# Final layer spread over four 32-partition quadrants, with its evacuation, staging buffer and output store reshaped to match

A Trainium2 kernel in raw Bass, reviewed for correctness before it was run.

## The reference

~~~python
import numpy as np
import jax
import jax.numpy as jnp
def _softmax(x, axis=-1):
    return jax.nn.softmax(x, axis=axis)
def _gelu(x):
    return jax.nn.gelu(x, approximate=True)
def _silu(x):
    return jax.nn.silu(x)
def _sigmoid(x):
    return jax.nn.sigmoid(x)
def _layernorm(x, axis=-1, eps=1e-05):
    m = jnp.mean(x, axis=axis, keepdims=True)
    v = jnp.var(x, axis=axis, keepdims=True)
    return (x - m) / jnp.sqrt(v + eps)
def _scatter_add(tgt, idx, src, axis=0):
    return tgt.at[idx].add(src)
def _segment_sum(src, seg, n):
    return jax.ops.segment_sum(src, seg, n)
kernel_name = 'mk_dlrm_tower_d1_rec_r8_cec4bd'
def setup_inputs(seed: int=0):
    np.random.seed(seed)
    _w = jnp.asarray
    def _rec_inputs():
        import jax
        import jax.numpy as jnp
        _tk = jax.random.key(seed)
        dense_ctx = jax.random.normal(jax.random.fold_in(_tk, 190), (2048, 16), jnp.float32)
        ids = jnp.stack([jax.random.randint(jax.random.fold_in(_tk, 200 + f), (2048,), 0, v, jnp.int32) for f, v in enumerate([1000, 12500, 1000, 1000, 1250, 12500, 125000, 1000, 1250, 12500, 1000, 1000, 1250, 1000, 12500, 12500, 1000, 1000, 12500, 1000, 1000, 1000, 1000, 1000, 1000, 12500, 12500, 12500, 1000, 1000, 1000, 1000])], axis=1)
        tbl_0 = 0.05 * jax.random.normal(jax.random.fold_in(_tk, 500 + 0), (1000, 128), jnp.float32)
        tbl_1 = 0.05 * jax.random.normal(jax.random.fold_in(_tk, 500 + 1), (12500, 128), jnp.float32)
        tbl_2 = 0.05 * jax.random.normal(jax.random.fold_in(_tk, 500 + 2), (1000, 128), jnp.float32)
        tbl_3 = 0.05 * jax.random.normal(jax.random.fold_in(_tk, 500 + 3), (1000, 128), jnp.float32)
        tbl_4 = 0.05 * jax.random.normal(jax.random.fold_in(_tk, 500 + 4), (1250, 128), jnp.float32)
        tbl_5 = 0.05 * jax.random.normal(jax.random.fold_in(_tk, 500 + 5), (12500, 128), jnp.float32)
        tbl_6 = 0.05 * jax.random.normal(jax.random.fold_in(_tk, 500 + 6), (125000, 128), jnp.float32)
        tbl_7 = 0.05 * jax.random.normal(jax.random.fold_in(_tk, 500 + 7), (1000, 128), jnp.float32)
        tbl_8 = 0.05 * jax.random.normal(jax.random.fold_in(_tk, 500 + 8), (1250, 128), jnp.float32)
        tbl_9 = 0.05 * jax.random.normal(jax.random.fold_in(_tk, 500 + 9), (12500, 128), jnp.float32)
        tbl_10 = 0.05 * jax.random.normal(jax.random.fold_in(_tk, 500 + 10), (1000, 128), jnp.float32)
        tbl_11 = 0.05 * jax.random.normal(jax.random.fold_in(_tk, 500 + 11), (1000, 128), jnp.float32)
        tbl_12 = 0.05 * jax.random.normal(jax.random.fold_in(_tk, 500 + 12), (1250, 128), jnp.float32)
        tbl_13 = 0.05 * jax.random.normal(jax.random.fold_in(_tk, 500 + 13), (1000, 128), jnp.float32)
        tbl_14 = 0.05 * jax.random.normal(jax.random.fold_in(_tk, 500 + 14), (12500, 128), jnp.float32)
        tbl_15 = 0.05 * jax.random.normal(jax.random.fold_in(_tk, 500 + 15), (12500, 128), jnp.float32)
        tbl_16 = 0.05 * jax.random.normal(jax.random.fold_in(_tk, 500 + 16), (1000, 128), jnp.float32)
        tbl_17 = 0.05 * jax.random.normal(jax.random.fold_in(_tk, 500 + 17), (1000, 128), jnp.float32)
        tbl_18 = 0.05 * jax.random.normal(jax.random.fold_in(_tk, 500 + 18), (12500, 128), jnp.float32)
        tbl_19 = 0.05 * jax.random.normal(jax.random.fold_in(_tk, 500 + 19), (1000, 128), jnp.float32)
        tbl_20 = 0.05 * jax.random.normal(jax.random.fold_in(_tk, 500 + 20), (1000, 128), jnp.float32)
        tbl_21 = 0.05 * jax.random.normal(jax.random.fold_in(_tk, 500 + 21), (1000, 128), jnp.float32)
        tbl_22 = 0.05 * jax.random.normal(jax.random.fold_in(_tk, 500 + 22), (1000, 128), jnp.float32)
        tbl_23 = 0.05 * jax.random.normal(jax.random.fold_in(_tk, 500 + 23), (1000, 128), jnp.float32)
        tbl_24 = 0.05 * jax.random.normal(jax.random.fold_in(_tk, 500 + 24), (1000, 128), jnp.float32)
        tbl_25 = 0.05 * jax.random.normal(jax.random.fold_in(_tk, 500 + 25), (12500, 128), jnp.float32)
        tbl_26 = 0.05 * jax.random.normal(jax.random.fold_in(_tk, 500 + 26), (12500, 128), jnp.float32)
        tbl_27 = 0.05 * jax.random.normal(jax.random.fold_in(_tk, 500 + 27), (12500, 128), jnp.float32)
        tbl_28 = 0.05 * jax.random.normal(jax.random.fold_in(_tk, 500 + 28), (1000, 128), jnp.float32)
        tbl_29 = 0.05 * jax.random.normal(jax.random.fold_in(_tk, 500 + 29), (1000, 128), jnp.float32)
        tbl_30 = 0.05 * jax.random.normal(jax.random.fold_in(_tk, 500 + 30), (1000, 128), jnp.float32)
        tbl_31 = 0.05 * jax.random.normal(jax.random.fold_in(_tk, 500 + 31), (1000, 128), jnp.float32)
        _rk = jax.random.fold_in(_tk, 7)
        W_top1 = 0.0441942 * jax.random.normal(jax.random.fold_in(_tk, 801), (512, 512), jnp.float32)
        W_top2 = 0.0441942 * jax.random.normal(jax.random.fold_in(_tk, 802), (512, 256), jnp.float32)
        W_top3 = 0.0625 * jax.random.normal(jax.random.fold_in(_tk, 803), (256, 1), jnp.float32)
        b_top1 = jnp.zeros((512,), jnp.float32)
        b_top2 = jnp.zeros((256,), jnp.float32)
        return (dense_ctx, ids, tbl_0, tbl_1, tbl_2, tbl_3, tbl_4, tbl_5, tbl_6, tbl_7, tbl_8, tbl_9, tbl_10, tbl_11, tbl_12, tbl_13, tbl_14, tbl_15, tbl_16, tbl_17, tbl_18, tbl_19, tbl_20, tbl_21, tbl_22, tbl_23, tbl_24, tbl_25, tbl_26, tbl_27, tbl_28, tbl_29, tbl_30, tbl_31, W_top1, b_top1, W_top2, b_top2, W_top3)
    dense_ctx, ids, tbl_0, tbl_1, tbl_2, tbl_3, tbl_4, tbl_5, tbl_6, tbl_7, tbl_8, tbl_9, tbl_10, tbl_11, tbl_12, tbl_13, tbl_14, tbl_15, tbl_16, tbl_17, tbl_18, tbl_19, tbl_20, tbl_21, tbl_22, tbl_23, tbl_24, tbl_25, tbl_26, tbl_27, tbl_28, tbl_29, tbl_30, tbl_31, W_top1, b_top1, W_top2, b_top2, W_top3 = _rec_inputs()
    def _L0_rec_setup():
        import jax, jax.numpy as jnp
        import numpy as np
        B, F, D = (2048, 32, 128)
        key = jax.random.key(seed)
        inputs = jax.random.normal(key, (B, F, D), dtype=jnp.float32)
        return {'inputs': inputs}
    _L0_rec_all = _L0_rec_setup()
    _L0_rec_in = {k: v for k, v in _L0_rec_all.items() if k in ()}
    del _L0_rec_all
    return {'dense_ctx': dense_ctx, 'ids': ids, 'tbl_0': tbl_0, 'tbl_1': tbl_1, 'tbl_2': tbl_2, 'tbl_3': tbl_3, 'tbl_4': tbl_4, 'tbl_5': tbl_5, 'tbl_6': tbl_6, 'tbl_7': tbl_7, 'tbl_8': tbl_8, 'tbl_9': tbl_9, 'tbl_10': tbl_10, 'tbl_11': tbl_11, 'tbl_12': tbl_12, 'tbl_13': tbl_13, 'tbl_14': tbl_14, 'tbl_15': tbl_15, 'tbl_16': tbl_16, 'tbl_17': tbl_17, 'tbl_18': tbl_18, 'tbl_19': tbl_19, 'tbl_20': tbl_20, 'tbl_21': tbl_21, 'tbl_22': tbl_22, 'tbl_23': tbl_23, 'tbl_24': tbl_24, 'tbl_25': tbl_25, 'tbl_26': tbl_26, 'tbl_27': tbl_27, 'tbl_28': tbl_28, 'tbl_29': tbl_29, 'tbl_30': tbl_30, 'tbl_31': tbl_31, 'W_top1': W_top1, 'b_top1': b_top1, 'W_top2': W_top2, 'b_top2': b_top2, 'W_top3': W_top3}
def reference(dense_ctx, ids, tbl_0, tbl_1, tbl_2, tbl_3, tbl_4, tbl_5, tbl_6, tbl_7, tbl_8, tbl_9, tbl_10, tbl_11, tbl_12, tbl_13, tbl_14, tbl_15, tbl_16, tbl_17, tbl_18, tbl_19, tbl_20, tbl_21, tbl_22, tbl_23, tbl_24, tbl_25, tbl_26, tbl_27, tbl_28, tbl_29, tbl_30, tbl_31, W_top1, b_top1, W_top2, b_top2, W_top3):
    import jax
    import jax.numpy as jnp
    def _L0_rec_ref(inputs):
        import jax, jax.numpy as jnp
        import numpy as np
        B, F, D = (2048, 32, 128)
        dot_products = jnp.einsum('bfd,bgd->bfg', inputs, inputs)
        num_feas = inputs.shape[1]
        iu, ju = jnp.triu_indices(num_feas, k=1)
        return dot_products[:, iu, ju]
    e = jnp.stack([tbl_0[ids[:, 0]], tbl_1[ids[:, 1]], tbl_2[ids[:, 2]], tbl_3[ids[:, 3]], tbl_4[ids[:, 4]], tbl_5[ids[:, 5]], tbl_6[ids[:, 6]], tbl_7[ids[:, 7]], tbl_8[ids[:, 8]], tbl_9[ids[:, 9]], tbl_10[ids[:, 10]], tbl_11[ids[:, 11]], tbl_12[ids[:, 12]], tbl_13[ids[:, 13]], tbl_14[ids[:, 14]], tbl_15[ids[:, 15]], tbl_16[ids[:, 16]], tbl_17[ids[:, 17]], tbl_18[ids[:, 18]], tbl_19[ids[:, 19]], tbl_20[ids[:, 20]], tbl_21[ids[:, 21]], tbl_22[ids[:, 22]], tbl_23[ids[:, 23]], tbl_24[ids[:, 24]], tbl_25[ids[:, 25]], tbl_26[ids[:, 26]], tbl_27[ids[:, 27]], tbl_28[ids[:, 28]], tbl_29[ids[:, 29]], tbl_30[ids[:, 30]], tbl_31[ids[:, 31]]], axis=1)
    z = _L0_rec_ref(e)
    z = z.reshape(z.shape[0], -1)
    h = jnp.concatenate([z, dense_ctx], axis=1)
    h = jnp.maximum(h @ W_top1 + b_top1, 0.0)
    h = jnp.maximum(h @ W_top2 + b_top2, 0.0)
    y = h @ W_top3
    return y
_drawn_inputs = setup_inputs
def setup_inputs(seed=0):
    import zlib
    import numpy as np
    out = dict(_drawn_inputs(seed))
    spreads = {'b_top1': (0.0, 0.1), 'b_top2': (0.0, 0.1)}
    factors = {}
    for name, (base, spread) in spreads.items():
        noise = np.random.default_rng([zlib.crc32(name.encode()), seed]).standard_normal(out[name].shape)
        drawn = base * np.exp(spread * noise) if base else spread * noise
        out[name] = jnp.asarray(drawn.astype(out[name].dtype))
    for name, factor in factors.items():
        out[name] = (out[name] * factor).astype(out[name].dtype)
    return out
~~~

## The kernel before

This version passed the check below.

~~~python
from contextlib import ExitStack
import concourse.bass as bass
from concourse import mybir
F32 = mybir.dt.float32
F32R = mybir.dt.float32r
I32 = mybir.dt.int32
ALU = mybir.AluOpType
ACT = mybir.ActivationFunctionType
P = 128
N_FEAT = 32
N_DENSE = 16
HALF = N_FEAT // 2
N_SEL = 12
SEL_ROWS = 1000
SEL_K = 8
SEL_P = SEL_ROWS // SEL_K
SEL_P16 = SEL_P // 16 * 16
K_HALF = SEL_K // 2
N_GATH = N_FEAT - N_SEL
CHUNK = 4
CHUNKS = [(c, min(CHUNK, N_GATH - c)) for c in range(0, N_GATH, CHUNK)]
NC = len(CHUNKS)
PAIR = 2 * P
UNITS = N_SEL // 2
UNIT_SLOTS = 2
HALF_SLOTS = 3
RAW_SLOTS = 4
def feature_slots(shapes):
    small = [f for f in range(N_FEAT) if shapes[f][0] == SEL_ROWS]
    selected = small[:N_SEL]
    return selected, [f for f in range(N_FEAT) if f not in selected]
def weight_rows(slots):
    def pair(a, b):
        i, j = sorted((slots[a], slots[b]))
        return i * N_FEAT - i * (i + 1) // 2 + j - i - 1
    n_pairs = N_FEAT * (N_FEAT - 1) // 2
    rows = []
    for g in range(HALF):
        for f in range(N_FEAT):
            h = f - HALF
            if f < HALF:
                rows.append(pair(f, g + HALF))
            elif h < g:
                rows.append(pair(f, g + HALF))
            elif h > g:
                rows.append(pair(g, h))
            else:
                rows.append(n_pairs + g)
    return rows
def dlrm_tower(nc, dense, ids, ids_selected, tables_selected, tables_gathered,
               w1, b1, w2, b2, w3, identity, row_numbers, upper_mask, out):
    n_samples = ids.shape[0]
    n_tiles = n_samples // P
    n_pairs = n_tiles // 2
    last = n_pairs - 1
    h1_n, h2_n = w2.shape
    K1, K2, K3 = w1.shape[0] // P, h1_n // P, h2_n // P
    assert n_pairs >= 3 and (K1, K2, K3) == (4, 4, 2) and NC == 5 and UNITS == 6 and n_pairs >= 4
    with ExitStack() as ctx:
        def sb(name, shape, dt=F32):
            return ctx.enter_context(nc.sbuf_tensor(name, shape, dt))
        def psum(name, shape, dt=F32):
            return ctx.enter_context(nc.psum_tensor(name, shape, dt))
        def sem(name):
            return ctx.enter_context(nc.semaphore(name))
        rows_T = sb("rows_T", [P, 2, P, N_FEAT])
        table_hi = sb("table_hi", [P, N_SEL, SEL_K, P], F32R)
        table_lo = sb("table_lo", [P, N_SEL, SEL_K, P], F32R)
        gathered = sb("gathered", [P, 2, N_GATH, P])
        onehot = sb("onehot", [P, HALF_SLOTS, K_HALF, 2, PAIR], F32R)
        id_rows = sb("id_rows", [P, UNIT_SLOTS, 2, PAIR], I32)
        tile_ids = sb("tile_ids", [P, n_tiles, N_GATH], I32)
        dense_sb = sb("dense_sb", [P, n_tiles, N_DENSE])
        ident = sb("ident", [P, P])
        row_no = sb("row_no", [P, SEL_K])
        mask = sb("mask", [P, HALF, HALF], I32)
        pairs = sb("pairs", [P, 2, N_FEAT, N_FEAT])
        w1_sb = sb("w1_sb", [P, K1, h1_n])
        w2_sb = sb("w2_sb", [P, K2, h2_n])
        vectors = sb("vectors", [P, K2 + 2 * K3])
        b1_sb, b2_sb, w3_sb = vectors[:, 0:K2], vectors[:, K2:K2 + K3], vectors[:, K2 + K3:]
        x0 = sb("x0", [P, K1, PAIR])
        x1 = sb("x1", [P, K2, PAIR])
        x2 = x0[:, 0:K3, :]
        y_sb = x1[0:1, 0, :]
        raw_slots = [pairs[:, 0, :, :].rearrange("p g f -> p (g f)"),
                     pairs[:, 1, :, :].rearrange("p g f -> p (g f)"),
                     x0[:, :, :].rearrange("p k s -> p (k s)"),
                     x1[:, :, :].rearrange("p k s -> p (k s)")]
        def raw(f):
            return raw_slots[f % RAW_SLOTS]
        sel_ps = psum("sel_ps", [P, 2, 2, PAIR])
        gram_ps = psum("gram_ps", [P, 4 * 16 * N_FEAT])
        work_ps = psum("work_ps", [P, 2, CHUNK, P])
        chunk_bank = [0, 1, 1, 0, 0, 1, 0, 1, 0, 1]
        pairs_bank = [0, 1]
        def layer_ps(bank, n):
            return work_ps[:, bank, 2 * n:2 * n + 2, :].rearrange("p a s -> p (a s)")
        def doubles():
            return gram_ps[:, :].rearrange("p (s a g) -> p s a g", a=2, g=N_FEAT)
        def singles(t):
            return gram_ps[:, t * P * N_FEAT // 4:(t + 1) * P * N_FEAT // 4].rearrange("p (s g) -> p s g", g=N_FEAT)
        row_no_in = sem("row_no_in")
        ident_in = sem("ident_in")
        consts_in = sem("consts_in")
        weights_in = sem("weights_in")
        table_in = [sem(f"table_in{f}") for f in range(N_SEL)]
        id_row_in = [sem(f"id_row_in{s}") for s in range(UNIT_SLOTS)]
        first_ids_in = sem("first_ids_in")
        tile_ids_in = sem("tile_ids_in")
        chunk_in = [[sem(f"chunk_in{b}_{c}") for c in range(NC)] for b in range(2)]
        hi_ready = sem("hi_ready")
        table_ready = sem("table_ready")
        onehot_ready = sem("onehot_ready")
        onehot_used = sem("onehot_used")
        sel_moved = sem("sel_moved")
        chunk_turned = sem("chunk_turned")
        chunk_moved = sem("chunk_moved")
        gram_done = sem("gram_done")
        gram_read = sem("gram_read")
        pairs_merged = sem("pairs_merged")
        pairs_ready = sem("pairs_ready")
        x0_done = sem("x0_done")
        x0_ready = sem("x0_ready")
        x1_done = sem("x1_done")
        x1_ready = sem("x1_ready")
        x2_done = sem("x2_done")
        x2_ready = sem("x2_ready")
        y_done = sem("y_done")
        y_ready = sem("y_ready")
        out_stored = sem("out_stored")
        def at(i, o, per_pair, more=0):
            return i * per_pair + (o * per_pair + more)
        def known_first(i, o):
            return isinstance(i, int) and i + o == 0
        block = ctx.enter_context(nc.Block())
        @block.sync
        def _(sp):
            def load_id_rows(i, o, u):
                slot = u % UNIT_SLOTS
                if u >= UNIT_SLOTS:
                    sp.wait_ge(onehot_ready, at(i, o, 2 * UNITS, 2 * (u - UNIT_SLOTS + 1)))
                elif not known_first(i, o):
                    sp.wait_ge(onehot_ready, at(i, o - 1, 2 * UNITS, 2 * (u + UNITS - UNIT_SLOTS + 1)))
                rows = ids_selected[2 * u:2 * u + 2, bass.ds(at(i, o, PAIR), PAIR)]
                sp.dma_start(id_rows[:, slot, :, :], rows.unsqueeze(0).broadcast_to([P, 2, PAIR])
                             ).then_inc(id_row_in[slot], 16)
            def load_table(f):
                if f >= RAW_SLOTS:
                    sp.wait_ge(table_ready, f - RAW_SLOTS + 1)
                sp.dma_start(raw(f)[0:SEL_P16, :], tables_selected[f, 0:SEL_P16, :]).then_inc(table_in[f], 16)
                sp.dma_start(raw(f)[SEL_P16:SEL_P, :], tables_selected[f, SEL_P16:SEL_P, :]
                             ).then_inc(table_in[f], 16)
            sp.dma_start(row_no[:, :], row_numbers).then_inc(row_no_in, 16)
            load_id_rows(0, 0, 0)
            load_table(0)
            load_table(1)
            load_id_rows(0, 0, 1)
            load_table(2)
            sp.dma_start(ident[:, :], identity).then_inc(ident_in, 16)
            load_table(3)
            for u in range(2, UNITS):
                load_table(2 * u)
                load_table(2 * u + 1)
                load_id_rows(0, 0, u)
            sp.dma_start(mask[:, :, :], upper_mask).then_inc(consts_in, 16)
            for q in range(4):
                sp.dma_start(dense_sb[32 * q:32 * q + 32, :, :],
                             dense.rearrange("(t s q) k -> q s t k", s=P // 4, q=4)[q]).then_inc(consts_in, 16)
            for src, dst in ((w1.rearrange("(k p) n -> p k n", p=P), w1_sb[:, :, :]),
                             (w2.rearrange("(k p) n -> p k n", p=P), w2_sb[:, :, :]),
                             (w3, w3_sb[:, :]), (b1, b1_sb[:, :]), (b2, b2_sb[:, :])):
                sp.dma_start(dst, src).then_inc(weights_in, 16)
            with sp.Fori(0, n_pairs - 1) as i:
                for u in range(UNITS):
                    load_id_rows(i, 1, u)
            sp.wait_ge(out_stored, n_pairs * 16)
        @block.gpsimd
        def _(pool):
            for p in range(n_pairs):
                for t in range(2):
                    if p == 0 and t == 0:
                        pool.wait_ge(first_ids_in, 16)
                    elif p == 0:
                        pool.wait_ge(tile_ids_in, 16)
                    for c, (first, n) in enumerate(CHUNKS):
                        if p > 0:
                            pool.wait_ge(chunk_turned, 2 * NC * (p - 1) + NC * t + c + 1)
                        pool.nop(nofuse=True)
                        for g in range(first, first + n):
                            slot_id = tile_ids[:, 2 * p + t, g:g + 1]
                            nc.gpsimd.indirect_dma_start(
                                gathered[:, t, g, :], None, tables_gathered[g],
                                bass.IndirectOffsetOnAxis(ap=slot_id, axis=0)).then_inc(chunk_in[t][c], 16)
        @block.tensor
        def _(pe):
            def turn(i, o, cc, bank=None):
                t, c = divmod(cc, NC)
                first, n = CHUNKS[c]
                pe.wait_ge(chunk_in[t][c], at(i, o, 16 * n, 16 * n))
                first_pair = known_first(i, o)
                if bank is not None:
                    pe.wait_ge(chunk_moved, at(i, o, 2 * NC, cc))
                elif cc == 1 and not first_pair:
                    pe.wait_ge(sel_moved, at(i, o, UNITS, 2))
                elif cc in (3, 5) and not first_pair:
                    pe.wait_ge(x0_ready, at(i, o - 1, 2, 1 if cc == 3 else 2))
                elif cc in (6, 7) and not first_pair:
                    pe.wait_ge(x1_ready, at(i, o - 1, 2, cc - 5))
                elif cc >= 2:
                    earlier = max(b for b in range(cc) if chunk_bank[b] == chunk_bank[cc])
                    pe.wait_ge(chunk_moved, at(i, o, 2 * NC, earlier + 1))
                for g in range(n):
                    last_op = nc.tensor.transpose(work_ps[:, chunk_bank[cc] if bank is None else bank, g, :], gathered[:, t, first + g, :],
                                                  ident[:, :])
                last_op.then_inc(chunk_turned, 1)
            def select(i, o, u):
                for h in range(2):
                    pe.wait_ge(onehot_ready, at(i, o, 2 * UNITS, 2 * u + h + 1))
                    if h == 0 and u >= 2:
                        pe.wait_ge(sel_moved, at(i, o, UNITS, u - 1))
                    elif h == 0 and not known_first(i, o):
                        pe.wait_ge(sel_moved, at(i, o - 1, UNITS, UNITS + u - 1))
                    for e in range(2):
                        for kk in range(K_HALF):
                            k = h * K_HALF + kk
                            for part in (table_hi, table_lo):
                                last_op = nc.tensor.matmul(sel_ps[:, u % 2, e, :], part[0:SEL_P, 2 * u + e, k, :],
                                                           onehot[0:SEL_P, (2 * u + h) % HALF_SLOTS, kk, e, :],
                                                           start=(e == 0 and k == 0 and part is table_hi),
                                                           stop=(e == 1 and k == SEL_K - 1 and part is table_lo))
                    last_op.then_inc(onehot_used, 1)
            def gram_waits(i, o, t):
                pe.wait_ge(chunk_moved, at(i, o, 2 * NC, NC * (t + 1)))
                pe.wait_ge(sel_moved, at(i, o, UNITS, UNITS))
                if not (known_first(i, o) and t == 0):
                    pe.wait_ge(gram_read, at(i, o, 2, t))
            def gram_part(t, first, n):
                for s in range(first, first + n):
                    for j in range(2):
                        rows = rows_T[:, t, 4 * s + 2 * j:4 * s + 2 * j + 2, :].rearrange("p a g -> p (a g)")
                        last_op = nc.tensor.matmul(gram_ps[64 * j:64 * j + 64, 64 * s:64 * s + 64], rows, rows,
                                                   start=True, stop=True)
                return last_op
            def gram_singles(t):
                for s in range(P // 4):
                    for j in range(4):
                        rows = rows_T[:, t, 4 * s + j, :]
                        last_op = nc.tensor.matmul(singles(t)[32 * j:32 * j + 32, s, :], rows, rows,
                                                   start=True, stop=True)
                last_op.then_inc(gram_done, 1)
            def turn_pairs(i, o, t, bank):
                pe.wait_ge(pairs_ready, at(i, o, 2, t + 1))
                for k in range(K1):
                    g = HALF + k * (P // N_FEAT)
                    last_op = nc.tensor.transpose(
                        work_ps[:, bank, k, :],
                        pairs[:, t, g:g + P // N_FEAT, :].rearrange("p g f -> p (g f)"), ident[:, :])
                last_op.then_inc(x0_done, 1)
            def layer3(i, o, bank=1):
                pe.wait_ge(x2_ready, at(i, o, 1, 1))
                for k in range(K3):
                    last_op = nc.tensor.matmul(layer_ps(bank, 0)[0:1, :], w3_sb[:, k:k + 1], x2[:, k, :],
                                               start=(k == 0), stop=(k == K3 - 1))
                last_op.then_inc(y_done, 1)
            def layer1(i, o, m):
                for n in range(2):
                    for k in range(K1):
                        first = (2 * m + n) * P
                        last_op = nc.tensor.matmul(layer_ps(m, n), w1_sb[:, k, first:first + P],
                                                   x0[:, k, :], start=(k == 0), stop=(k == K1 - 1))
                last_op.then_inc(x1_done, 1)
            def layer2(i, o):
                pe.wait_ge(x1_ready, at(i, o, 2, 2))
                for n in range(K3):
                    for k in range(K2):
                        last_op = nc.tensor.matmul(layer_ps(0, n), w2_sb[:, k, n * P:(n + 1) * P],
                                                   x1[:, k, :], start=(k == 0), stop=(k == K2 - 1))
                last_op.then_inc(x2_done, 1)
            def to_first_gram(i, o):
                turn(i, o, 0)
                select(i, o, 2)
                turn(i, o, 1)
                pe.wait_ge(chunk_moved, at(i, o, 2 * NC, 1))
                turn_pairs(i, o - 1, 0, pairs_bank[0])
                select(i, o, 3)
                turn(i, o, 2)
                turn(i, o, 3)
                select(i, o, 4)
                pe.wait_ge(chunk_moved, at(i, o, 2 * NC, 3))
                turn_pairs(i, o - 1, 1, pairs_bank[1])
                turn(i, o, 4)
                select(i, o, 5)
                turn(i, o, 5)
                for m in range(2):
                    pe.wait_ge(chunk_moved, at(i, o, 2 * NC, 5 + m))
                    layer1(i, o - 1, m)
                gram_waits(i, o, 0)
                gram_part(0, 0, 32).then_inc(gram_done, 1)
                turn(i, o, 6)
                turn(i, o, 7)
            for u in range(UNITS):
                pe.wait_ge(table_ready, 2 * u + 2)
                select(0, 0, u)
                if u == 1:
                    pe.wait_ge(ident_in, 16)
                for cc in ((), (0,), (1, 2), (3, 4), (5,), (6, 7))[u]:
                    turn(0, 0, cc)
            gram_waits(0, 0, 0)
            gram_part(0, 0, P // 4).then_inc(gram_done, 1)
            select(0, 1, 0)
            turn(0, 0, 8)
            turn(0, 0, 9)
            select(0, 1, 1)
            gram_waits(0, 0, 1)
            gram_part(1, 0, P // 4).then_inc(gram_done, 1)
            pe.wait_ge(weights_in, 80)
            with pe.Fori(0, n_pairs - 2) as i:
                to_first_gram(i, 1)
                select(i, 2, 0)
                turn(i, 1, 8)
                turn(i, 1, 9)
                select(i, 2, 1)
                pe.wait_ge(chunk_moved, at(i, 1, 2 * NC, 9))
                layer2(i, 0)
                gram_waits(i, 1, 1)
                gram_part(1, 0, 32).then_inc(gram_done, 1)
                layer3(i, 0)
            def layer1_tile(t):
                pe.wait_ge(x0_ready, 2 * last + t + 1)
                for n in range(K2):
                    for k in range(K1):
                        last_op = nc.tensor.matmul(work_ps[:, 1 - t, n, :], w1_sb[:, k, n * P:(n + 1) * P],
                                                   x0[:, k, t * P:(t + 1) * P],
                                                   start=(k == 0), stop=(k == K1 - 1))
                last_op.then_inc(x1_done, 1)
            def layer2_tile(t):
                pe.wait_ge(x1_ready, 2 * last + t + 1)
                for n in range(K3):
                    for k in range(K2):
                        last_op = nc.tensor.matmul(work_ps[:, 1 - t, n, :], w2_sb[:, k, n * P:(n + 1) * P],
                                                   x1[:, k, t * P:(t + 1) * P],
                                                   start=(k == 0), stop=(k == K2 - 1))
                last_op.then_inc(x2_done, 1)
            def layer3_tile(t):
                pe.wait_ge(x2_ready, last + t + 1)
                for k in range(K3):
                    last_op = nc.tensor.matmul(work_ps[0:1, 1 - t, K3, :], w3_sb[:, k:k + 1],
                                               x2[:, k, t * P:(t + 1) * P],
                                               start=(k == 0), stop=(k == K3 - 1))
                last_op.then_inc(y_done, 1)
            to_first_gram(0, last)
            pe.wait_ge(chunk_moved, 2 * NC * last + 7)
            layer2(0, last - 1)
            turn(0, last, 8, 1)
            layer3(0, last - 1, 0)
            turn(0, last, 9, 1)
            pe.wait_ge(y_ready, last)
            turn_pairs(0, last, 0, 0)
            gram_waits(0, last, 1)
            gram_singles(1)
            layer1_tile(0)
            turn_pairs(0, last, 1, 0)
            layer1_tile(1)
            layer2_tile(0)
            layer2_tile(1)
            layer3_tile(0)
            layer3_tile(1)
        @block.scalar
        def _(act):
            def move_chunk(i, o, cc, bank=None):
                t, c = divmod(cc, NC)
                first, n = CHUNKS[c]
                act.wait_ge(chunk_turned, at(i, o, 2 * NC, cc + 1))
                nc.scalar.activation(
                    rows_T[:, t, :, N_SEL + first:N_SEL + first + n],
                    work_ps[:, chunk_bank[cc] if bank is None else bank, 0:n, :].rearrange("p f s -> p s f"), ACT.Copy).then_inc(chunk_moved, 1)
            def move_unit(i, o, u):
                if u == 0 and not known_first(i, o):
                    act.wait_ge(gram_done, at(i, o, 2))
                act.wait_ge(onehot_used, at(i, o, 2 * UNITS, 2 * u + 2))
                nc.scalar.activation(rows_T[:, :, :, 2 * u:2 * u + 2].rearrange("p t s e -> p (t s) e"),
                                     sel_ps[:, u % 2, :, :].rearrange("p e s -> p s e"), ACT.Copy
                                     ).then_inc(sel_moved, 1)
            def move_x0(i, o, t, bank):
                act.wait_ge(x0_done, at(i, o, 2, t + 1))
                nc.scalar.activation(
                    x0[:, :, t * P:(t + 1) * P].rearrange("p k (s q) -> p k q s", q=4),
                    work_ps[:, bank, :, :].rearrange("p k (q s) -> p k q s", q=4), ACT.Copy).then_inc(x0_ready, 1)
            def move_x1(i, o, m):
                act.wait_ge(x1_done, at(i, o, 2, m + 1))
                if m == 0 and not known_first(i, o):
                    act.wait_ge(out_stored, at(i, o, 16))
                for n in range(2 * m, 2 * m + 2):
                    last_op = nc.scalar.activation(x1[:, n, :], layer_ps(m, n % 2), ACT.Relu,
                                                   bias=b1_sb[:, n:n + 1])
                last_op.then_inc(x1_ready, 1)
            def move_x2(i, o):
                act.wait_ge(x2_done, at(i, o, 1, 1))
                for n in range(K3):
                    last_op = nc.scalar.activation(x2[:, n, :], layer_ps(0, n), ACT.Relu,
                                                   bias=b2_sb[:, n:n + 1])
                last_op.then_inc(x2_ready, 1)
            def move_y(i, o, bank=1):
                act.wait_ge(y_done, at(i, o, 1, 1))
                nc.scalar.activation(y_sb[:, :], layer_ps(bank, 0)[0:1, :], ACT.Copy).then_inc(y_ready, 1)
                act.wait_ge(y_ready, at(i, o, 1, 1))
                act.dma_start(out[:, bass.ds(at(i, o, PAIR), PAIR)], y_sb[:, :]).then_inc(out_stored, 16)
            def to_first_gram(i, o):
                move_chunk(i, o, 0)
                move_unit(i, o, 2)
                move_chunk(i, o, 1)
                move_x0(i, o - 1, 0, pairs_bank[0])
                move_unit(i, o, 3)
                move_chunk(i, o, 2)
                move_chunk(i, o, 3)
                move_unit(i, o, 4)
                move_x0(i, o - 1, 1, pairs_bank[1])
                move_chunk(i, o, 4)
                move_unit(i, o, 5)
                move_chunk(i, o, 5)
                move_x1(i, o - 1, 0)
                move_x1(i, o - 1, 1)
            def step_and_next(i, o):
                to_first_gram(i, o)
                for cc in range(6, 2 * NC):
                    move_chunk(i, o, cc)
                move_x2(i, o - 1)
                move_unit(i, o + 1, 0)
                move_y(i, o - 1)
                move_unit(i, o + 1, 1)
            act.dma_start(tile_ids[:, 0, :], ids[0:P, :]).then_inc(first_ids_in, 16)
            act.dma_start(tile_ids[:, 1:, :], ids[P:, :].rearrange("(t p) g -> p t g", p=P)
                          ).then_inc(tile_ids_in, 16)
            def split_table(f):
                act.wait_ge(table_in[f], 32)
                nc.scalar.activation(table_hi[0:SEL_P, f, :, :].rearrange("p k d -> p (k d)"),
                                     raw(f)[0:SEL_P, :], ACT.Copy).then_inc(hi_ready, 1)
            split_table(0)
            split_table(1)
            for u in range(UNITS):
                if u + 1 < UNITS:
                    split_table(2 * u + 2)
                    split_table(2 * u + 3)
                move_unit(0, 0, u)
                for cc in ((), (0,), (1, 2), (3, 4), (5,), (6, 7))[u]:
                    move_chunk(0, 0, cc)
            move_chunk(0, 0, 8)
            move_chunk(0, 0, 9)
            move_unit(0, 1, 0)
            move_unit(0, 1, 1)
            act.wait_ge(weights_in, 80)
            step_and_next(0, 1)
            with act.Fori(0, n_pairs - 3) as i:
                step_and_next(i, 2)
            to_first_gram(0, last)
            move_chunk(0, last, 6)
            move_chunk(0, last, 7)
            move_x2(0, last - 1)
            move_chunk(0, last, 8, 1)
            move_y(0, last - 1, 0)
            move_chunk(0, last, 9, 1)
            def move_x1_tile(t):
                act.wait_ge(x1_done, 2 * last + t + 1)
                if t == 0:
                    act.wait_ge(out_stored, 16 * last)
                for n in range(K2):
                    last_op = nc.scalar.activation(x1[:, n, t * P:(t + 1) * P], work_ps[:, 1 - t, n, :],
                                                   ACT.Relu, bias=b1_sb[:, n:n + 1])
                last_op.then_inc(x1_ready, 1)
            def move_x2_tile(t):
                act.wait_ge(x2_done, last + t + 1)
                for n in range(K3):
                    last_op = nc.scalar.activation(x2[:, n, t * P:(t + 1) * P], work_ps[:, 1 - t, n, :],
                                                   ACT.Relu, bias=b2_sb[:, n:n + 1])
                last_op.then_inc(x2_ready, 1)
            def move_y_tile(t):
                act.wait_ge(y_done, last + t + 1)
                nc.scalar.activation(y_sb[:, t * P:(t + 1) * P], work_ps[0:1, 1 - t, K3, :], ACT.Copy
                                     ).then_inc(y_ready, 1)
            move_x0(0, last, 0, 0)
            move_x0(0, last, 1, 0)
            move_x1_tile(0)
            move_x1_tile(1)
            move_x2_tile(0)
            move_x2_tile(1)
            move_y_tile(0)
            move_y_tile(1)
            act.wait_ge(y_ready, last + 2)
            act.dma_start(out[:, last * PAIR:n_samples], y_sb[:, :]).then_inc(out_stored, 16)
        @block.vector
        def _(dve):
            def compare(i, o, u, halves=(0, 1)):
                slot = u % UNIT_SLOTS
                dve.wait_ge(id_row_in[slot], at(i, o, 16 * UNITS // UNIT_SLOTS, 16 * (u // UNIT_SLOTS + 1)))
                for h in halves:
                    if not (known_first(i, o) and 2 * u + h < HALF_SLOTS):
                        dve.wait_ge(onehot_used, at(i, o, 2 * UNITS, 2 * u + h - HALF_SLOTS + 1))
                    for kk in range(K_HALF):
                        k = h * K_HALF + kk
                        for e in range(2):
                            last_op = nc.vector.tensor_scalar(onehot[:, (2 * u + h) % HALF_SLOTS, kk, e, :],
                                                              id_rows[:, slot, e, :], row_no[:, k:k + 1], None,
                                                              ALU.is_equal)
                    last_op.then_inc(onehot_ready, 1)
            def turn_gram(i, o, t, q):
                if q == 0:
                    dve.wait_ge(gram_done, at(i, o, 2, t + 1))
                quadrant = slice(32 * q, 32 * q + 32)
                last_op = nc.vector.transpose(pairs[quadrant, t, :, :],
                                              doubles()[quadrant, :, q % 2, :].rearrange("p s g -> p g s"))
                if q == 3:
                    last_op.then_inc(gram_read, 1)
            def turn_gram_singles(i, o, t):
                dve.wait_ge(gram_done, at(i, o, 2, t + 1))
                nc.vector.transpose(pairs[:, t, :, :], singles(t).rearrange("p s g -> p g s")
                                    ).then_inc(gram_read, 1)
            def merge_pairs(i, o, t):
                dve.wait_ge(gram_read, at(i, o, 2, t + 1))
                dve.nop(nofuse=True)
                nc.vector.copy_predicated(pairs[:, t, HALF:, HALF:], mask[:, :, :], pairs[:, t, 0:HALF, 0:HALF]
                                          ).then_inc(pairs_merged, 1)
                dve.wait_ge(pairs_merged, at(i, o, 2, t + 1))
                diagonal = pairs[:, t, HALF:, :].rearrange("p g f -> p (g f)")[:, HALF::N_FEAT + 1]
                nc.vector.tensor_copy(diagonal, dense_sb[:, bass.ds(at(i, o, 2, t), 1), :].rearrange(
                    "p t k -> p (t k)")).then_inc(pairs_ready, 1)
            def split_table(f):
                dve.wait_ge(hi_ready, f + 1)
                nc.vector.tensor_tensor(table_lo[0:SEL_P, f, :, :].rearrange("p k d -> p (k d)"),
                                        raw(f)[0:SEL_P, :],
                                        table_hi[0:SEL_P, f, :, :].rearrange("p k d -> p (k d)").bitcast(F32),
                                        ALU.subtract).then_inc(table_ready, 1)
            def to_first_gram(i, o):
                for q in range(4):
                    turn_gram(i, o - 1, 1, q)
                compare(i, o, 3, (1,))
                merge_pairs(i, o - 1, 1)
                compare(i, o, 4)
                compare(i, o, 5)
            def gram0_and_next(i, o):
                compare(i, o + 1, 0)
                compare(i, o + 1, 1, (0,))
                for q in range(4):
                    turn_gram(i, o, 0, q)
                compare(i, o + 1, 1, (1,))
                merge_pairs(i, o, 0)
                compare(i, o + 1, 2)
                compare(i, o + 1, 3, (0,))
            dve.wait_ge(row_no_in, 16)
            compare(0, 0, 0)
            split_table(0)
            split_table(1)
            for u in range(1, UNITS):
                split_table(2 * u)
                split_table(2 * u + 1)
                compare(0, 0, u)
            dve.wait_ge(consts_in, 80)
            gram0_and_next(0, 0)
            with dve.Fori(0, n_pairs - 2) as i:
                to_first_gram(i, 1)
                gram0_and_next(i, 1)
            to_first_gram(0, last)
            for q in range(4):
                turn_gram(0, last, 0, q)
            merge_pairs(0, last, 0)
            turn_gram_singles(0, last, 1)
            merge_pairs(0, last, 1)
def kernel(**inputs):
    import numpy as np
    import concourse.bacc as bacc
    from concourse.bass_utils import run_bass_kernel_spmd
    tables = [np.asarray(inputs[f"tbl_{f}"]) for f in range(N_FEAT)]
    selected, gathered = feature_slots([t.shape for t in tables])
    ids = np.asarray(inputs["ids"])
    arrays = {
        "dense": np.asarray(inputs["dense_ctx"]),
        "ids": ids[:, gathered],
        "ids_selected": ids[:, selected].T,
        "tables_selected": np.stack([tables[f].reshape(SEL_P, SEL_K * P) for f in selected]),
        **{f"table_{f}": tables[f] for f in gathered},
        "w1": np.asarray(inputs["W_top1"])[weight_rows(selected + gathered)],
        "b1": np.asarray(inputs["b_top1"]).reshape(-1, P).T,
        "w2": np.asarray(inputs["W_top2"]),
        "b2": np.asarray(inputs["b_top2"]).reshape(-1, P).T,
        "w3": np.asarray(inputs["W_top3"]).reshape(-1, P).T,
        "identity": np.eye(P, dtype=np.float32),
        "row_numbers": np.arange(P * SEL_K, dtype=np.float32).reshape(P, SEL_K),
        "upper_mask": np.tile(np.triu(np.ones((HALF, HALF), np.int32), 1), (P, 1, 1)),
    }
    arrays = {name: np.ascontiguousarray(a) for name, a in arrays.items()}
    nc = bacc.Bacc("TRN2", target_bir_lowering=False, num_devices=1)
    dram = {name: nc.dram_tensor(name, a.shape, mybir.dt.from_np(a.dtype), kind="ExternalInput").ap()
            for name, a in arrays.items()}
    n_samples = ids.shape[0]
    out = nc.dram_tensor("out", (1, n_samples), F32, kind="ExternalOutput").ap()
    dlrm_tower(nc, dram["dense"], dram["ids"], dram["ids_selected"], dram["tables_selected"],
               [dram[f"table_{f}"] for f in gathered], dram["w1"], dram["b1"], dram["w2"], dram["b2"],
               dram["w3"], dram["identity"], dram["row_numbers"], dram["upper_mask"], out)
    result = run_bass_kernel_spmd(nc, [arrays], core_ids=[0])
    return result.results[0]["out"].reshape(n_samples, 1)
~~~

## The change

The last layer used to produce one row of 256 outputs on partition 0, so ScalarE evacuated 256 elements on a single lane. This version runs four matmuls per contraction step. Each uses the `w3` column repeated 32 times as the stationary operand, takes a quarter of each tile's samples, and writes its own 32-partition quadrant. ScalarE then copies only 64 columns per pair (32 per tile at the end) over all partitions. The store picks partitions 0, 32, 64 and 96 and writes them back to DRAM in sample order.

~~~diff
--- before.py
+++ after.py
@@ -20,8 +20,9 @@
 CHUNK = 4
 CHUNKS = [(c, min(CHUNK, N_GATH - c)) for c in range(0, N_GATH, CHUNK)]
 NC = len(CHUNKS)
 PAIR = 2 * P
+Q = P // 4
 UNITS = N_SEL // 2
 UNIT_SLOTS = 2
 HALF_SLOTS = 3
 RAW_SLOTS = 4
@@ -81,9 +82,9 @@
         b1_sb, b2_sb, w3_sb = vectors[:, 0:K2], vectors[:, K2:K2 + K3], vectors[:, K2 + K3:]
         x0 = sb("x0", [P, K1, PAIR])
         x1 = sb("x1", [P, K2, PAIR])
         x2 = x0[:, 0:K3, :]
-        y_sb = x1[0:1, 0, :]
+        y_sb = x1[:, 0, 0:2 * Q].rearrange("p (t s) -> p t s", t=2)
         raw_slots = [pairs[:, 0, :, :].rearrange("p g f -> p (g f)"),
                      pairs[:, 1, :, :].rearrange("p g f -> p (g f)"),
                      x0[:, :, :].rearrange("p k s -> p (k s)"),
                      x1[:, :, :].rearrange("p k s -> p (k s)")]
@@ -130,8 +131,10 @@
         y_ready = sem("y_ready")
         out_stored = sem("out_stored")
         def at(i, o, per_pair, more=0):
             return i * per_pair + (o * per_pair + more)
+        def out_rows(first):
+            return out[:, bass.ds(first, PAIR)].rearrange("o (t q s) -> (o q) t s", t=2, q=4)
         def known_first(i, o):
             return isinstance(i, int) and i + o == 0
         block = ctx.enter_context(nc.Block())
         @block.sync
@@ -259,10 +262,14 @@
                 last_op.then_inc(x0_done, 1)
             def layer3(i, o, bank=1):
                 pe.wait_ge(x2_ready, at(i, o, 1, 1))
                 for k in range(K3):
-                    last_op = nc.tensor.matmul(layer_ps(bank, 0)[0:1, :], w3_sb[:, k:k + 1], x2[:, k, :],
-                                               start=(k == 0), stop=(k == K3 - 1))
+                    samples = x2[:, k, :].rearrange("p (t q s) -> p q t s", t=2, q=4)
+                    for q in range(4):
+                        last_op = nc.tensor.matmul(
+                            work_ps[32 * q:32 * q + 32, bank, 0, 0:2 * Q].rearrange("p (t s) -> p t s", t=2),
+                            w3_sb[:, k:k + 1].to_broadcast([P, 32]), samples[:, q, :, :],
+                            start=(k == 0), stop=(k == K3 - 1))
                 last_op.then_inc(y_done, 1)
             def layer1(i, o, m):
                 for n in range(2):
                     for k in range(K1):
@@ -344,11 +351,14 @@
                 last_op.then_inc(x2_done, 1)
             def layer3_tile(t):
                 pe.wait_ge(x2_ready, last + t + 1)
                 for k in range(K3):
-                    last_op = nc.tensor.matmul(work_ps[0:1, 1 - t, K3, :], w3_sb[:, k:k + 1],
-                                               x2[:, k, t * P:(t + 1) * P],
-                                               start=(k == 0), stop=(k == K3 - 1))
+                    for q in range(4):
+                        first = t * P + q * Q
+                        last_op = nc.tensor.matmul(work_ps[32 * q:32 * q + 32, 1 - t, K3, 0:Q],
+                                                   w3_sb[:, k:k + 1].to_broadcast([P, 32]),
+                                                   x2[:, k, first:first + Q],
+                                                   start=(k == 0), stop=(k == K3 - 1))
                 last_op.then_inc(y_done, 1)
             to_first_gram(0, last)
             pe.wait_ge(chunk_moved, 2 * NC * last + 7)
             layer2(0, last - 1)
@@ -402,11 +412,12 @@
                                                    bias=b2_sb[:, n:n + 1])
                 last_op.then_inc(x2_ready, 1)
             def move_y(i, o, bank=1):
                 act.wait_ge(y_done, at(i, o, 1, 1))
-                nc.scalar.activation(y_sb[:, :], layer_ps(bank, 0)[0:1, :], ACT.Copy).then_inc(y_ready, 1)
+                nc.scalar.activation(y_sb, work_ps[:, bank, 0, 0:2 * Q].rearrange("p (t s) -> p t s", t=2),
+                                     ACT.Copy).then_inc(y_ready, 1)
                 act.wait_ge(y_ready, at(i, o, 1, 1))
-                act.dma_start(out[:, bass.ds(at(i, o, PAIR), PAIR)], y_sb[:, :]).then_inc(out_stored, 16)
+                act.dma_start(out_rows(at(i, o, PAIR)), y_sb[0:P:32, :, :]).then_inc(out_stored, 16)
             def to_first_gram(i, o):
                 move_chunk(i, o, 0)
                 move_unit(i, o, 2)
                 move_chunk(i, o, 1)
@@ -475,10 +486,9 @@
                                                    ACT.Relu, bias=b2_sb[:, n:n + 1])
                 last_op.then_inc(x2_ready, 1)
             def move_y_tile(t):
                 act.wait_ge(y_done, last + t + 1)
-                nc.scalar.activation(y_sb[:, t * P:(t + 1) * P], work_ps[0:1, 1 - t, K3, :], ACT.Copy
-                                     ).then_inc(y_ready, 1)
+                nc.scalar.activation(y_sb[:, t, :], work_ps[:, 1 - t, K3, 0:Q], ACT.Copy).then_inc(y_ready, 1)
             move_x0(0, last, 0, 0)
             move_x0(0, last, 1, 0)
             move_x1_tile(0)
             move_x1_tile(1)
@@ -486,9 +496,9 @@
             move_x2_tile(1)
             move_y_tile(0)
             move_y_tile(1)
             act.wait_ge(y_ready, last + 2)
-            act.dma_start(out[:, last * PAIR:n_samples], y_sb[:, :]).then_inc(out_stored, 16)
+            act.dma_start(out_rows(last * PAIR), y_sb[0:P:32, :, :]).then_inc(out_stored, 16)
         @block.vector
         def _(dve):
             def compare(i, o, u, halves=(0, 1)):
                 slot = u % UNIT_SLOTS
~~~

## The check

The check is the build for the chip, then a run in the instruction-level simulator with its race detector on. The run must end, and the outputs must be finite and agree with the reference within bounds. The ways it can end:

A. it passes
B. a data race: two accesses to the same memory (SBUF, PSUM or DRAM) that nothing orders, a PSUM bank conflict among them
C. a semaphore race: a wait that different increments can meet, or an increment or clear that is not ordered with a wait and can change what the wait sees
D. deadlock or hang: instructions wait on each other for ever, whether the build finds the cycle, the simulator stops, or the run times out
E. NaN or inf turns up in an output or on the way
F. wrong values: finite, but they differ from the reference by more than the check allows
G. a read of memory that was never written or still holds another tile's data, or an access out of bounds
H. the build refuses the kernel: no space, an operand or instruction that the hardware rules do not allow, or a check of the builder such as low-precision accumulation
I. the chip stops the program with an error

## The review, before the run

**Index mapping.** `move_x0` undoes the `(q s)` order, so the columns of `x0`, and of `x2` after it, are in sample order.
- `layer3` splits them as `(t q s)`, so quadrant q, column `32t+s` holds sample `128t+32q+s`.
- `out_rows` views DRAM as `"o (t q s) -> (o q) t s"`, shape [4,2,32] with steps 32, 128, 1. The source `y_sb[0:P:32, :, :]` is also [4,2,32].
- `layer3_tile` uses `first = t * P + q * Q`, and `move_y_tile` writes `y_sb[:, t, :]`, which is the same mapping. Safe.

**PSUM accumulation.** With k outer and q inner, four groups are open in one bank, each with `start=(k == 0)`. Each output starts at `32 * q` and covers exactly one quadrant. The Trainium skill's PSUM page puts the cleared zero region at bank × written quadrant, so q=1's start leaves q=0's bits alone. Each k=1 matmul therefore adds. The last write is k=1, q=3 and carries `y_done`; PE completes in order, and `gram_singles` already relies on one increment after four quadrants.

**Bank 1 in the loop.** The writes now cover quadrants 1 to 3 as well.
- The previous user is chunk 9. `gram_waits(i, 1, 1)` requires `chunk_moved` at 10(i+1)+10, so it has been read.
- The next writer is `turn(i, o, 1)`, which waits `sel_moved` ≥ 6p+2. ScalarE issues `move_y` before the unit-1 move that reaches that count.
- Between these points `move_unit` reads `sel_ps` and VectorE reads `gram_ps`, so neither touches `work_ps`. Safe.

**Bank 0 in the tail.**
- `layer3(0, last - 1, 0)` waits `x2_ready` ≥ last, so layer 2's result has left the bank.
- `turn(..., 8, 1)` and `turn(..., 9, 1)` use bank 1.
- `pe.wait_ge(y_ready, last)` holds `turn_pairs(0, last, 0, 0)` back.
- `layer3_tile(t)` writes bank 1-t after `x2_ready` last+t+1, when `move_x2_tile(t)` has read that bank. Safe.

**`y_sb` reuse.** It is now `x1[:, 0, 0:64]` on all partitions.
- Layer 2 reads `x1` before layer 3 on PE, and `move_y` waits `y_done`.
- The store waits `y_ready`. The next overwrite, `move_x1` with m=0, waits `out_stored` ≥ 16p.
- In the tail, both `layer2_tile` calls precede `layer3_tile(0)`. `move_x1_tile(0)` waits 16·last. Safe.

**Counts.** `y_done` and `y_ready` still rise by one per pair, then by two in the tail. The last store waits `last + 2`. `out_stored` reaches 16·n_pairs. No wait lost or gained an increment.

**Uninitialised reads.** `move_y` reads 128 partitions × 64 columns. Four quadrants of 32 broadcast columns write all of them. The tail reads 32 columns, all written.

**Operand legality.**
- M=32 outputs at partitions 0/32/64/96 with K=128 already occur in `gram_singles`.
- The output [32,2,32] matches the moving operand [128,2,32], N=64, inside one bank.
- The ScalarE operands step single partitions from 0.
- The 32-partition step occurs only on the DMA source, in dim 0, where partitions belong.
- Runs are 128 B, slow but legal.

**Least trust.** The new access-pattern forms deserve it.
- `w3_sb[:, k:k + 1].to_broadcast([P, 32])` is a zero-step stationary operand.
- `(o q)` merges a size-1 dim of step 2048 with q, whose step × count is 128. A strict merge check that does not skip size-1 dims would refuse it.
- `y_sb[0:P:32]` is a stepped partition slice.

A zero column step lies within the −1,023 to 1,024 range that the TensorE page gives for fast weight load. Stepped slicing is already used in `merge_pairs`, though only on a free dim. Nothing shown forbids any of the three. A second, smaller doubt is whether the simulator clears written-bits per quadrant; if it cleared the whole bank, the k=0 partial sums of quadrants 0 to 2 would be lost.

**Numerics.** The sums are the same fp32 two-step contraction of 256 terms.

Chances: A 78%, B 4%, C 1%, D 1%, E 1%, F 4%, G 2%, H 8%, I 1%.
Forecast: A.

## The result

The version passed the check. It also gave the right result on a Trainium2 chip.

## Which parts matter

Each of these was run through the same check:

- the change without its part at lines 406 to 408 (from `nc.scalar.activation(y_sb[:, :], layer_ps(bank, 0)[0:1, :], ACT.Copy).`) of the kernel before: was refused by the build ("AssertionError: activation partition size mismatch: AP[0] has 128 partitions, AP[1] has 1 partitions /   line 379, in dlrm_tower: @block.scalar /   line 463, in _: step_and_next(0, 1)")
- the change without its part at lines 479 to 490 (from `nc.scalar.activation(y_sb[:, t * P:(t + 1) * P], work_ps[0:1, 1 - t, K`) of the kernel before: was refused by the build ("IndexError: slice (Some(0), Some(128), None) for dimension 1 is out of range [0, 2] for [128, 2, 32] /   line 607, in kernel: dlrm_tower(nc, dram["dense"], dram["ids"], dram["ids_selected"], dram["tables_selected"], /   line 379, in dlrm_tower: @block.scalar")

## Why

**Accumulation in one bank.** This is the riskiest place. `layer3` and `layer3_tile` loop over k outside and q inside, so four accumulation groups stand open in one bank, and each opens with `start=(k == 0)`. Every output slice begins at `32 * q` and fills one 32-partition quadrant. The Trainium skill's page on PSUM says that such a start clears the written-bits of the bank only in the quadrants it writes, so the start for q=1 leaves q=0 alone and each k=1 matmul adds. Had the four groups shared one quadrant in different columns, each start would have cleared the earlier groups' bits, and their k=1 matmuls would have overwritten the k=0 half. That variant is not run, but correct values from the simulator and the chip fit the per-quadrant rule.

**Sample order.** `move_x0` leaves `x0` in sample order, and `x2` inherits it. `layer3` splits by `(t q s)`, `layer3_tile` starts at `t * P + q * Q`, and `out_rows` rearranges `"o (t q s) -> (o q) t s"`. All three agree that sample 128t+32q+s sits at quadrant q, column 32t+s of `y_sb`; in the tail `move_y_tile` writes tile t's 32 columns to `y_sb[:, t, :]`. Swapping q and s in `layer3` alone would give finite but permuted outputs (not run).

**Reuse of `x1` as `y_sb`.** The staging area now covers `x1[:, 0, 0:2 * Q]` on all partitions instead of one row.
- Layer 2 still reads that memory, but it comes before layer 3 on PE, and `move_y` waits on `y_done`. In the tail, both `layer2_tile` calls precede `layer3_tile(0)`.
- The next overwrite is `move_x1` with m=0, which waits `act.wait_ge(out_stored, at(i, o, 16))`, that is 16p for pair p. Without it, the next hidden layer could overwrite rows that the store is still reading (not run).

**PSUM hand-over.** In the loop, the bank-1 result is read by `move_y`. ScalarE then waits on `y_ready` before it issues the unit-1 move, which raises `sel_moved` to the value that the next `turn(i, o, 1)` needs. In the tail, `pe.wait_ge(y_ready, last)` stands before `turn_pairs(0, last, 0, 0)`, which writes bank 0 again.

**Counts.** With 8 pairs, PE's loop makes 6 trips and the tail finishes pair 6, so `y_done` reaches 7. The two tile calls bring it to 9, and `y_ready` rises with it to 9, the `last + 2` that the final store awaits. `out_stored` ends at 128, which the sync engine awaits as `n_pairs * 16`.

**Runs with a part left out.** Both stopped in the build. With the old `move_y`, the copy paired a 128-partition output with a 1-partition input: "activation partition size mismatch: AP[0] has 128 partitions, AP[1] has 1 partitions". With the old `move_y_tile` and last store, the slice 0 to 128 did not fit the new dimension of size 2. So the new shape of `y_sb` forces both evacuation sites to change with it, and the builder catches a half-made edit there.

**Not settled.** No run restores the old matmuls under the new evacuation. By the code, rows 32, 64 and 96 would then hold older finite data of that bank, which would give wrong values (not run). Nor is it shown that `to_broadcast([P, 32])` is needed for the result: the store takes only partitions 0, 32, 64 and 96, and the other rows of the bank were already written by earlier work. A single-column version is not run. No timing is shown, so any speed gain is open.

## On a chip

This version also gave the right result on a Trainium2 chip, so for the run made nothing is left open as to values. The Trainium skill's page on PSUM says that when two engines meet in one bank and quadrant the hardware does not arbitrate but raises an error and can lose data. Here the waits in the code order the accesses to `work_ps` that the change touches.

## The review in hindsight

The forecast was right. The deciding step was "Each output starts at `32 * q` and covers exactly one quadrant", which covers both places, `layer3` and `layer3_tile`, where the change opens interleaved accumulation groups. The index mapping and the counts of `y_done`, `y_ready` and `out_stored` were also worked out and hold.

One argument is weak. For the zero-step stationary operand the review cited the column-step range for fast weight load. That range belongs to a mode which the same page limits to 128 weights and a dtype other than FP32. Here `w3_sb` is FP32 and only 32 columns are loaded, so the range says nothing about this operand. Its legality was settled by the build, not by that line. The review did list the form among the places that deserve least trust and kept 8% for a refusal, which was a fair hedge.

## What to carry to other kernels

When several accumulation groups, each with its own start, are open at once in one PSUM bank, check that each output starts on a 32-partition boundary and that no two groups share a quadrant, because a start clears the written-bits of the bank in every quadrant it writes. When a staging buffer changes shape, find every writer and every store of it: here two half-made edits were refused by the build. If the buffer grows over memory that another layer uses, recheck that the existing waits cover the new footprint.
